# A change to a kernel

A Trainium2 kernel in raw Bass. Each change is traced through the code before it is run; then its result is given, and at the end why.

## The inputs

From the reference program:

~~~python
kernel_name = 'mk_flamingo_gated_d2_seqx_r8_421dc9'
~~~

The reference program's inputs, by name, type and shape:

~~~text
x: float32 [4, 256, 256]
ctx_1024: float32 [4, 256, 128]
mask_BxS2_bf1: bool [4, 256]
g_xattn: float32 [2]
g_ffn: float32 [2]
L0_xattn_in_proj_w: float32 [256, 128]
L0_xattn_conv_w: float32 [256, 1, 4]
L0_xattn_conv_b: float32 [256]
L0_xattn_x_proj_w: float32 [40, 256]
L0_xattn_dt_proj_w: float32 [256, 8]
L0_xattn_dt_proj_b: float32 [256]
L0_xattn_A_log: float32 [256, 16]
L0_xattn_D: float32 [256]
L0_ffn_gate_w: float32 [64, 256]
L0_ffn_wg: float32 [64, 256, 96]
L0_ffn_wu: float32 [64, 256, 96]
L0_ffn_wd: float32 [64, 96, 256]
L1_xattn_Wq: float32 [256, 2048]
L1_xattn_Wk: float32 [128, 1024]
L1_xattn_Wv: float32 [128, 1024]
L1_xattn_Wo: float32 [2048, 256]
L1_ffn_w1: float32 [1024, 256]
L1_ffn_b1: float32 [1024]
L1_ffn_ln_g: float32 [1024]
L1_ffn_ln_b: float32 [1024]
L1_ffn_w2: float32 [256, 1024]
L1_ffn_b2: float32 [256]
~~~

## The kernel

This version passes the check below. Parts that the changes do not touch are left out, as marked.

~~~python
from contextlib import ExitStack
import concourse.bass as bass
from concourse import mybir
ALU = mybir.AluOpType
ACT = mybir.ActivationFunctionType
AX = mybir.AxisListType
F32 = mybir.dt.float32
F32R = mybir.dt.float32r
BF16 = mybir.dt.bfloat16
I32 = mybir.dt.int32
U32 = mybir.dt.uint32
U8 = mybir.dt.uint8
P = 128
class Chain:
    def __init__(self, engine, sem):
        self.engine, self.sem, self.base, self.n = engine, sem, 0, 0
    def step(self, ins):
        self.n += 1
        ins.then_inc(self.sem, 1)
    def wait(self, back=0):
        self.engine.wait_ge(self.sem, self.base + self.n - back)
    def link(self, ins):
        self.step(ins)
        self.wait()
B, L, H, DM = 4, 256, 256, 128
NT = B * L // P
NS, NCONV, DTR = 16, 4, 8
DT = H // P
E, K, CAP, I = 64, 8, 64, 96
SLOTS = E * CAP
NH, NKV, DH = 16, 8, 128
FI = 1024
FT = FI // P
EPS = 1e-5
MAGIC = 12582912.0
GROUP = 4
RING = 4
NG = E // GROUP
NPAIR = E // 2
PAD = NCONV - 1
MASKED = -1e30
def build_program(nc, t, out):
    with ExitStack() as ctx:
        mamba_scope = ExitStack()
        def sb(name, shape, dt=F32, scope=ctx):
            return scope.enter_context(nc.sbuf_tensor(name, shape, dt))
        def sem(name):
            return ctx.enter_context(nc.semaphore(name))
        ps = ctx.enter_context(nc.psum_tensor("ps", [P, 8, 512], F32))
        xin = nc.dram_tensor("expert_in", (SLOTS, H), F32, kind="Internal").ap()
        eout = nc.dram_tensor("expert_out", (SLOTS + 1, H), F32, kind="Internal").ap()
# ... lines 52 to 55 left out
        before = sb("before", [P, P], BF16)
        mhalf = sb("mhalf", [P, 8])
        x = sb("x", [P, NT, H])
        xn = sb("xn", [P, NT, H])
        ctxT = sb("ctxT", [P, B, PAD + L])
        ctx_tm = sb("ctx_tm", [P, NT, DM])
        gates = sb("gates", [P, 4])
        tg = sb("tg", [P, 4])
        stats = sb("stats", [P, NT, 6])
        mv = sb("mv", [P, NT, 2])
        ve = sb("ve", [P, NT])
        rstd = sb("rstd", [P, NT])
        idx_s = sb("idx_s", [P, NT * K], I32)
        idx_g = sb("idx_g", [P, NT * K], I32)
        wv = sb("wv", [P, NT * K])
        mbias = sb("mbias", [P, B, L], BF16)
        alive = sb("alive", [P, B])
# ... lines 73 to 75 left out
        def msb(name, shape, dt=F32):
            return sb(name, shape, dt, mamba_scope)
# ... lines 78 to 127 left out
        mqk = [sb(f"mqk{k}", [P, NH, 2, DM], F32R) for k in range(2)]
        nvo = [sb(f"nvo{k}", [P, NH, H], F32R) for k in range(2)]
# ... lines 130 to 141 left out
        def psb(name, shape, dt=F32):
            return sb(name, shape, dt, prep_scope)
# ... lines 144 to 153 left out
        G = sb("G", [P, 2, K, H])
        xb = ebuf[:, 0:2 * H].rearrange("p (a h) -> p a h", a=2)
        mb = sb("mb", [P, L], BF16)
        spare = sb("spare", [P, 2])
        xnT3 = [sb(f"xnT3_{k}", [P, 2, L], F32R) for k in range(2)]
        cT = [sb(f"cT{k}", [P, L], F32R) for k in range(2)]
        cS = [sb(f"cS{k}", [P, 2, DM], F32R) for k in range(2)]
        qT = [sb(f"qT{k}", [P, 2, 2, L], F32R) for k in range(2)]
        sneg = ebuf[:, 2 * H:6 * H].rearrange("p (a b l) -> p a b l", a=2, b=2)
        smin = sb("smin", [P, 2, 2])
        pr = sb("pr", [P, 2, 2, L])
        psum_ = sb("psum_", [P, 2, 2])
        pinv = sb("pinv", [P, 2, 2])
        pn = sb("pn", [P, 2, 2, L])
# ... lines 168 to 214 left out
        sg_ready, hT_ready, down_done, eo_ready = sem("sg_ready"), sem("hT_ready"), sem("down_done"), sem("eo_ready")
        d_gath = [sem(f"d_gath{k}") for k in range(2)]
        combined, ve3_ready, rstd3_ready = sem("combined"), sem("ve3_ready"), sem("rstd3_ready")
        xn3_ready, xnT3_in_psum, xnT3_hi, xnT3_ready = (sem("xn3_ready"), sem("xnT3_in_psum"), sem("xnT3_hi"),
                                                        sem("xnT3_ready"))
        c_hi, c_ready = sem("c_hi"), sem("c_ready")
        q_done, q_hi, q_ready = sem("q_done"), sem("q_hi"), sem("q_ready")
        s_done, s_masked, p_exp, p_inv, p_ready = (sem("s_done"), sem("s_masked"), sem("p_exp"), sem("p_inv"),
                                                   sem("p_ready"))
        pT_in_psum, pT_hi, pT_ready = sem("pT_in_psum"), sem("pT_hi"), sem("pT_ready")
        av_done, o_hi, o_ready, o_added = sem("av_done"), sem("o_hi"), sem("o_ready"), sem("o_added")
        x3_ready = sem("x3_ready")
# ... lines 227 to 231 left out
        mb_ready = sem("mb_ready")
        f_hs1, f_steps = sem("f_hs1"), sem("f_steps")
        comb_steps, ln_steps, inv_steps = sem("comb_steps"), sem("ln_steps"), sem("inv_steps")
        block = ctx.enter_context(nc.Block())
        def bank(k):
            return ps[:, k, :]
        def cols(ap, a, b):
            return ap[:, a:b]
        @block.sync
# ... lines 241 to 283 left out
            def rows(p, j, wait):
                if wait is not None:
                    sp_.wait_ge(xeT_in_psum, wait)
                at = slice(P * p, P * p + P) if isinstance(p, int) else bass.ds(P * p, P)
                dma(xe[:, j % 4], xin[at]).then_inc(d_xe[j % 4], 16)
# ... lines 289 to 303 left out
            def store(c, k):
                sp_.wait_ge(f_out, c + 1)
                dst = out_rows[c] if isinstance(c, int) else \
                    out_rows[bass.ds(c, 1)].rearrange("a p h -> (a p) h")
                dma(dst, yb[:, k, :]).then_inc(d_out[k], 16)
# ... lines 309 to 316 left out
        def _(pool):
# ... lines 318 to 353 left out
            def put(p, j):
                pool.wait_ge(eo_ready, p + 1)
                at = slice(P * p, P * p + P) if isinstance(p, int) else bass.ds(P * p, P)
                pool.dma_start(eout[at], eo[:, j % 2]).then_inc(d_eo[j % 2], 16)
# ... lines 358 to 360 left out
            for k in range(2):
                pool.wait_ge(d_eo[k], 16 * (NPAIR // 2))
            pool.wait_ge(mn_ready, 2 * NKV)
            pool.wait_ge(wternT_ready, 4)
            for b in range(B):
                if b:
                    pool.wait_ge(combined, 2 * b)
                for cc in range(2):
                    for k in range(K):
                        at = (2 * b + cc) * K + k
                        nc.gpsimd.indirect_dma_start(
                            G[:, cc, k, :], None, eout, bass.IndirectOffsetOnAxis(ap=idx_g[:, at:at + 1], axis=0),
                            bounds_check=SLOTS, oob_is_err=False).then_inc(d_gath[cc], 16)
                pool.wait_ge(ve3_ready, b + 1)
                nc.gpsimd.tensor_tensor(rstd[:, 2 * b:2 * b + 2], ve[:, 2 * b:2 * b + 2], mhalf[:, 0:2], ALU.pow)\
                    .then_inc(rstd3_ready, 1)
                for i in range(NH * b, NH * b + NH):
                    pool.wait_ge(p_inv, i + 1)
                    if i > 1:
                        pool.wait_ge(pT_in_psum, i - 1)
                    for tt in range(2):
                        last = nc.gpsimd.tensor_scalar(pn[:, i % 2, tt, :], pr[:, i % 2, tt, :],
                                                       pinv[:, i % 2, tt:tt + 1], 1.0, ALU.mult, ALU.mult)
                    last.then_inc(p_ready, 1)
            with pool.Fori(0, NT) as c:
                for k, at in enumerate((0, 1, 2, 1)):
                    pool.wait_ge(f_ve, 4 * c + k + 1)
                    nc.gpsimd.tensor_tensor(fs[:, 4 + at:5 + at], fs[:, at:at + 1], mhalf[:, 0:1], ALU.pow)\
                        .then_inc(f_root, 1)
        @block.scalar
        def _(act):
            chain = Chain(act, act_steps)
            A = nc.scalar.activation
# ... lines 394 to 462 left out
            def turn(p, j):
                act.wait_ge(xeT_in_psum, p + 1)
                if not isinstance(p, int) or p > 1:
                    act.wait_ge(gu_done, p - 1)
                A(xeT[:, j % 2].rearrange("p a b -> p (a b)"), bank(j % 2)[:, 0:2 * P], ACT.Copy).then_inc(xeT_ready, 1)
            def gate(p, j):
                act.wait_ge(gu_done, p + 1)
                if not isinstance(p, int) or p > 1:
                    act.wait_ge(hT_ready, p - 1)
                A(sg[:, j % 2, :], ps[0:I, 2 + j % 2, 0:P], ACT.Silu).then_inc(sg_ready, 1)
# ... lines 473 to 484 left out
            def split_hi(b):
                if not isinstance(b, int) or b:
                    act.wait_ge(o_added, NH * b)
                src = ctxT[:, b, PAD:] if isinstance(b, int) else \
                    ctxT[:, bass.ds(b, 1), PAD:].rearrange("p a l -> p (a l)")
                A(cT[0][:], src, ACT.Copy).then_inc(c_hi, 1)
                A(cS[0][:], ctx_tm[:, bass.ds(2 * b, 2), :], ACT.Copy).then_inc(c_hi, 1)
                act.wait_ge(xnT3_in_psum, b + 1)
                A(xnT3[0][:].rearrange("p a b -> p (a b)"), bank(0), ACT.Copy).then_inc(xnT3_hi, 1)
            def q_high(b, hp):
                i = 8 * b + hp
                act.wait_ge(q_done, i + 1)
                if not isinstance(b, int) or b or hp > 1:
                    act.wait_ge(s_done, 2 * i - 2)
                A(qT[0][:, hp % 2].rearrange("p a b -> p (a b)"), bank(0), ACT.Copy).then_inc(q_hi, 1)
            def exps(b, h):
                i = NH * b + h
                act.wait_ge(s_masked, i + 1)
                if not isinstance(b, int) or b or h > 1:
                    act.wait_ge(p_ready, i - 1)
                for tt in range(2):
                    last = A(pr[:, h % 2, tt, :], sneg[:, h % 2, tt, :], ACT.Exp, scale=-1.0,
                             bias=smin[:, h % 2, tt:tt + 1], accum_out=psum_[:, h % 2, tt:tt + 1])
                last.then_inc(p_exp, 1)
            def pT_high(b, h):
                i = NH * b + h
                act.wait_ge(pT_in_psum, i + 1)
                if not isinstance(b, int) or b or h > 1:
                    act.wait_ge(av_done, i - 1)
                A(pT[0][:, h % 2].rearrange("p a b -> p (a b)"), bank(3 + h % 2), ACT.Copy).then_inc(pT_hi, 1)
            def o_high(b, h):
                i = NH * b + h
                act.wait_ge(av_done, i + 1)
                if not isinstance(b, int) or b or h > 1:
                    act.wait_ge(o_added, i - 1)
                A(oT[0][:, h % 2], bank(5)[:, 0:L], ACT.Copy).then_inc(o_hi, 1)
            def attend(b):
                split_hi(b)
                q_high(b, 0)
                for h in range(NH + 2):
                    if h % 2 == 1 and h // 2 + 1 < NH // 2:
                        q_high(b, h // 2 + 1)
                    if h < NH:
                        exps(b, h)
                    if 1 <= h <= NH:
                        pT_high(b, h - 1)
                    if h >= 2:
                        o_high(b, h - 2)
            attend(0)
            with act.Fori(1, B) as b:
                attend(b)
            def ffn(c, k):
                act.wait_ge(f_xn, c + 1)
                A(sqbuf[:, 0:H], xn[:, k, :], ACT.Square, accum_out=fs[:, 8:9]).then_inc(f_sq, 1)
                act.wait_ge(f_qT, c + 1)
                A(xqT, bank(0).bitcast(BF16)[:, 0:H], ACT.Copy).then_inc(f_qTr, 1)
                act.wait_ge(f_h, c + 1)
                A(hbuf[:, k, :], hbuf[:, k, :], ACT.Silu).then_inc(f_hs, 1)
                act.wait_ge(f_hs, c + 1)
                A(hbuf[:, k, :], hbuf[:, k, :], ACT.Gelu).then_inc(f_act, 1)
                act.wait_ge(f_hn, c + 1)
                A(sqbuf, hbuf[:, k, :], ACT.Square, accum_out=fs[:, 9:10]).then_inc(f_sq2, 1)
                act.wait_ge(f_hqT, c + 1)
                A(hqT, bank(3).bitcast(BF16), ACT.Copy).then_inc(f_hqTr, 1)
# ... lines 549 to 552 left out
        def _(pe):
# ... lines 554 to 745 left out
            def mm3(o, lhs, rhs, start, stop):
                pe.matmul(o, lhs[0], rhs[0], start=start, stop=False)
                pe.matmul(o, lhs[0], rhs[1], start=False, stop=False)
                return pe.matmul(o, lhs[1], rhs[0], start=False, stop=stop)
            def turn_xn3(b):
                pe.wait_ge(xn3_ready, b + 1)
                if not isinstance(b, int) or b:
                    pe.wait_ge(q_ready, 8 * b)
                else:
                    pe.wait_ge(eo_ready, NPAIR)
                for j in range(2):
                    for cc in range(2):
                        last = pe.transpose(ps[:, 0, L * j + P * cc:L * j + P * cc + P],
                                            xn[:, cc, P * j:P * j + P], ident[:])
                last.then_inc(xnT3_in_psum, 1)
            def queries(b, hp):
                i = 8 * b + hp
                if hp == 0:
                    pe.wait_ge(xnT3_ready, b + 1)
                else:
                    pe.wait_ge(q_ready, i)
                for hh in range(2):
                    for j in range(2):
                        last = mm3(ps[:, 0, L * hh:L * hh + L], [m[:, 2 * hp + hh, j, :] for m in mqk],
                                   [v[:, j, :] for v in xnT3], j == 0, j == 1)
                last.then_inc(q_done, 1)
            def scores(b, h):
                i = NH * b + h
                if h % 2 == 0:
                    pe.wait_ge(q_ready, 8 * b + h // 2 + 1)
                if h == 0:
                    pe.wait_ge(c_ready, b + 1)
                if not isinstance(b, int) or b or h > 1:
                    pe.wait_ge(s_masked, i - 1)
                for tt in range(2):
                    last = mm3(ps[:, 1 + h % 2, L * tt:L * tt + L],
                               [q[:, h // 2 % 2, h % 2, P * tt:P * tt + P] for q in qT], [v[:] for v in cT], True, True)
                last.then_inc(s_done, 1)
            def turn_p(b, h):
                i = NH * b + h
                pe.wait_ge(p_ready, i + 1)
                if not isinstance(b, int) or b or h > 1:
                    pe.wait_ge(pT_ready, i - 1)
                for st in range(2):
                    for tt in range(2):
                        last = pe.transpose(ps[:, 3 + h % 2, L * st + P * tt:L * st + P * tt + P],
                                            pn[:, h % 2, tt, P * st:P * st + P], ident[:])
                last.then_inc(pT_in_psum, 1)
            def values(b, h):
                i = NH * b + h
                pe.wait_ge(pT_ready, i + 1)
                if not isinstance(b, int) or b or h:
                    pe.wait_ge(o_ready, i)
                for st in range(2):
                    last = mm3(ps[:, 5, 0:L], [v[:, st, :] for v in cS], [v[:, h % 2, st, :] for v in pT],
                               st == 0, st == 1)
                last.then_inc(av_done, 1)
            def project(b, h):
                i = NH * b + h
                pe.wait_ge(o_ready, i + 1)
                if h == 0 and (not isinstance(b, int) or b):
                    pe.wait_ge(x3_ready, b)
                for tt in range(2):
                    last = mm3(ps[:, 6 + tt, 0:H], [v[:, h % 2, P * tt:P * tt + P] for v in oT],
                               [n[:, h, :] for n in nvo], h == 0, h == NH - 1)
                last.then_inc(o_added, 1)
            def attend(b):
                turn_xn3(b)
                queries(b, 0)
                for h in range(NH + 3):
                    if h < NH:
                        scores(b, h)
                    if h % 2 == 0 and h // 2 + 1 < NH // 2:
                        queries(b, h // 2 + 1)
                    if h >= 3:
                        project(b, h - 3)
                    if 2 <= h <= NH + 1:
                        values(b, h - 2)
                    if 1 <= h <= NH:
                        turn_p(b, h - 1)
            attend(0)
            with pe.Fori(1, B) as b:
                attend(b)
            def ffn(c):
                pe.wait_ge(f_q, c + 1)
                for j in range(2):
                    last = pe.transpose(bank(0).bitcast(BF16)[:, P * j:P * j + P], xq[:, P * j:P * j + P], identb[:])
                last.then_inc(f_qT, 1)
                pe.wait_ge(f_qTr, c + 1)
                for n in range(2):
                    for j in range(2):
                        last = pe.matmul(bank(1 + n), xqT[:, P * j:P * j + P], w1T[:, j, 512 * n:512 * n + 512],
                                         start=(j == 0), stop=(j == 1))
                last.then_inc(f_hs1, 1)
                pe.wait_ge(f_hq, c + 1)
                for j in range(FT):
                    last = pe.transpose(bank(3).bitcast(BF16)[:, P * j:P * j + P], hq[:, P * j:P * j + P], identb[:])
                last.then_inc(f_hqT, 1)
                pe.wait_ge(f_hqTr, c + 1)
                for j in range(FT):
                    last = pe.matmul(ps[:, 4, 0:H], hqT[:, P * j:P * j + P], w2T[:, j, :],
                                     start=(j == 0), stop=(j == FT - 1))
                last.then_inc(f_y, 1)
# ... lines 849 to 852 left out
        def _(dve):
            V = nc.vector
# ... lines 855 to 1050 left out
            def take_out(p, j):
                dve.wait_ge(down_done, p + 1)
                if not isinstance(p, int) or p > 1:
                    dve.wait_ge(d_eo[j % 2], 16 * (p // 2) if isinstance(p, int) else 8 * (p - j % 2))
                V.tensor_copy(eo[:, j % 2, :], ps[:, 4 + j % 2, 0:H]).then_inc(eo_ready, 1)
# ... lines 1056 to 1066 left out
            take_out(NPAIR - 1, 1)
            def hold():
                V.memset(spare[:, 0:1], 0.0)
            def combine(b):
                for cc in range(2):
                    c = 2 * b + cc
                    dve.wait_ge(d_gath[cc], 16 * K * (b + 1))
                    for k in range(K):
                        w = wv[:, c * K + k:c * K + k + 1] if isinstance(b, int) else wv[:, bass.ds(c * K + k, 1)]
                        if k == 0:
                            last = V.tensor_scalar(G[:, cc, 0, :], G[:, cc, 0, :], w, None, ALU.mult)
                        else:
                            dve.wait_ge(comb_steps, 8 * c + k)
                            last = V.scalar_tensor_tensor(G[:, cc, 0, :], G[:, cc, k, :], w, G[:, cc, 0, :],
                                                          ALU.mult, ALU.add)
                        last.then_inc(comb_steps, 1)
                    xc = x[:, bass.ds(c, 1), :].rearrange("p a h -> p (a h)")
                    dve.wait_ge(comb_steps, 8 * c + 8)
                    V.scalar_tensor_tensor(xb[:, cc, :], G[:, cc, 0, :], tg[:, 2:3], xc, ALU.mult, ALU.add)\
                        .then_inc(combined, 1)
                    dve.wait_ge(combined, c + 1)
                    V.bn_stats(stats[:, cc, :], xb[:, cc, :]).then_inc(ln_steps, 1)
                    dve.wait_ge(ln_steps, 2 * c + 1)
                    hold()
                    V.bn_aggr(mv[:, cc, :], stats[:, cc, :]).then_inc(ln_steps, 1)
                dve.wait_ge(ln_steps, 4 * b + 4)
                V.tensor_scalar(ve[:, bass.ds(2 * b, 2)], mv[:, 0:2, 1], EPS, None, ALU.add).then_inc(ve3_ready, 1)
                dve.wait_ge(rstd3_ready, b + 1)
                if isinstance(b, int) and b == 0:
                    dve.wait_ge(d_scat[0], 16 * 32)
                else:
                    dve.wait_ge(xnT3_in_psum, b)
                for cc in range(2):
                    c = 2 * b + cc
                    last = V.tensor_scalar(xn[:, cc, :], xb[:, cc, :], mv[:, cc, 0:1], rstd[:, bass.ds(c, 1)],
                                           ALU.subtract, ALU.mult)
                last.then_inc(xn3_ready, 1)
                V.tensor_copy(mb[:], mbias[:, bass.ds(b, 1), :].rearrange("p a l -> p (a l)")).then_inc(mb_ready, 1)
            def low(dst, src, hi, s):
                V.tensor_tensor(dst, src, hi.bitcast(F32), ALU.subtract).then_inc(s, 1)
            def split_lo(b):
                dve.wait_ge(c_hi, 2 * b + 2)
                V.tensor_tensor(cT[1][:], ctxT[:, bass.ds(b, 1), PAD:].rearrange("p a l -> p (a l)"),
                                cT[0][:].bitcast(F32), ALU.subtract)
                low(cS[1][:].rearrange("p a b -> p (a b)"),
                    ctx_tm[:, bass.ds(2 * b, 2), :].rearrange("p a b -> p (a b)"),
                    cS[0][:].rearrange("p a b -> p (a b)"), c_ready)
                dve.wait_ge(xnT3_hi, b + 1)
                low(xnT3[1][:].rearrange("p a b -> p (a b)"), bank(0), xnT3[0][:].rearrange("p a b -> p (a b)"),
                    xnT3_ready)
            def q_low(b, hp):
                dve.wait_ge(q_hi, 8 * b + hp + 1)
                if not isinstance(b, int) or b or hp > 1:
                    dve.wait_ge(s_done, 2 * (8 * b + hp) - 2)
                low(qT[1][:, hp % 2].rearrange("p a b -> p (a b)"), bank(0),
                    qT[0][:, hp % 2].rearrange("p a b -> p (a b)"), q_ready)
            def masked(b, h):
                i = NH * b + h
                dve.wait_ge(s_done, i + 1)
                if not isinstance(b, int) or b or h > 1:
                    dve.wait_ge(p_exp, i - 1)
                if h == 0:
                    dve.wait_ge(mb_ready, b + 1)
                hold()
                for tt in range(2):
                    last = V.tensor_tensor_reduce(sneg[:, h % 2, tt, :], ps[:, 1 + h % 2, L * tt:L * tt + L], mb[:],
                                                  -(DH ** -0.5), 3e38, ALU.add, ALU.min,
                                                  accum_out=smin[:, h % 2, tt:tt + 1])
                last.then_inc(s_masked, 1)
            def inverse(b, h):
                i = NH * b + h
                dve.wait_ge(p_exp, i + 1)
                if not isinstance(b, int) or b or h > 1:
                    dve.wait_ge(p_ready, i - 1)
                V.reciprocal(pinv[:, h % 2, :], psum_[:, h % 2, :]).then_inc(inv_steps, 1)
                dve.wait_ge(inv_steps, i + 1)
                V.tensor_scalar(pinv[:, h % 2, :], pinv[:, h % 2, :], alive[:, bass.ds(b, 1)], None, ALU.mult)\
                    .then_inc(p_inv, 1)
            def pT_low(b, h):
                i = NH * b + h
                dve.wait_ge(pT_hi, i + 1)
                if not isinstance(b, int) or b or h > 1:
                    dve.wait_ge(av_done, i - 1)
                low(pT[1][:, h % 2].rearrange("p a b -> p (a b)"), bank(3 + h % 2),
                    pT[0][:, h % 2].rearrange("p a b -> p (a b)"), pT_ready)
            def o_low(b, h):
                i = NH * b + h
                dve.wait_ge(o_hi, i + 1)
                if not isinstance(b, int) or b or h > 1:
                    dve.wait_ge(o_added, i - 1)
                low(oT[1][:, h % 2], bank(5)[:, 0:L], oT[0][:, h % 2], o_ready)
            def attend(b):
                combine(b)
                split_lo(b)
                q_low(b, 0)
                for h in range(NH + 2):
                    if h < NH:
                        masked(b, h)
                    if h % 2 == 1 and h // 2 + 1 < NH // 2:
                        q_low(b, h // 2 + 1)
                    if 1 <= h <= NH:
                        pT_low(b, h - 1)
                    if h < NH:
                        inverse(b, h)
                    if h >= 2:
                        o_low(b, h - 2)
                dve.wait_ge(o_added, NH * b + NH)
                for tt in range(2):
                    xc = x[:, bass.ds(2 * b + tt, 1), :].rearrange("p a h -> p (a h)")
                    last = V.scalar_tensor_tensor(xc, ps[:, 6 + tt, 0:H], tg[:, 1:2], xb[:, tt, :], ALU.mult, ALU.add)
                last.then_inc(x3_ready, 1)
            dve.wait_ge(mask_ready, 1)
            attend(0)
            with dve.Fori(1, B) as b:
                attend(b)
            dve.wait_ge(x3_ready, B)
            dve.wait_ge(xnT3_in_psum, B)
            dve.wait_ge(d_vec, 64)
# ... lines 1185 to 1196 left out
                def link(ins):
                    n[0] += 1
                    ins.then_inc(f_steps, 1)
                    dve.wait_ge(f_steps, per * c + n[0])
# ... lines 1201 to 1247 left out
def kernel(**inputs):
# ... lines 1249 to 1253 left out
    for name, value in inputs.items():
# ... lines 1255 to 1259 left out
        tensors[key] = nc.dram_tensor(f"in_{key}", a.shape, mybir.dt.from_np(a.dtype), kind="ExternalInput").ap()
    out = nc.dram_tensor("out_0", (B, L, H), F32, kind="ExternalOutput").ap()
# ... lines 1262 to 1265 left out
~~~

## The check

Each version is built for the chip and then run in the instruction-level simulator with its race detector on. The run must end, and the outputs must be finite and agree with the reference within bounds. A version can fail by a data race, a semaphore race, a deadlock, NaN or inf, wrong values, a read of memory that it has not written, or a refusal by the build. The simulator fills memory that was never written with NaN and refuses most reads of bytes that still belong to an earlier tile.

## Change 1, to the kernel above

~~~diff
--- before.py
+++ after.py
@@ -155,10 +155,14 @@
         xb = ebuf[:, 0:2 * H].rearrange("p (a h) -> p a h", a=2)
         mb = sb("mb", [P, L], BF16)
         spare = sb("spare", [P, 2])
+        spare_pool = sb("spare_pool", [P, 2])
+        idx_b = sb("idx_b", [P, 2 * K], I32)
+        ve3 = sb("ve3", [P, 2])
+        rstd3 = sb("rstd3", [P, 2])
         xnT3 = [sb(f"xnT3_{k}", [P, 2, L], F32R) for k in range(2)]
         cT = [sb(f"cT{k}", [P, L], F32R) for k in range(2)]
         cS = [sb(f"cS{k}", [P, 2, DM], F32R) for k in range(2)]
-        qT = [sb(f"qT{k}", [P, 2, 2, L], F32R) for k in range(2)]
+        qT = [sb(f"qT{k}", [P, 2, L], F32R) for k in range(2)]
         sneg = ebuf[:, 2 * H:6 * H].rearrange("p (a b l) -> p a b l", a=2, b=2)
         smin = sb("smin", [P, 2, 2])
         pr = sb("pr", [P, 2, 2, L])
@@ -218,6 +222,7 @@
         xn3_ready, xnT3_in_psum, xnT3_hi, xnT3_ready = (sem("xn3_ready"), sem("xnT3_in_psum"), sem("xnT3_hi"),
                                                         sem("xnT3_ready"))
         c_hi, c_ready = sem("c_hi"), sem("c_ready")
+        idx_here, cs_hi, cs_ready, x2_kept = sem("idx_here"), sem("cs_hi"), sem("cs_ready"), sem("x2_kept")
         q_done, q_hi, q_ready = sem("q_done"), sem("q_hi"), sem("q_ready")
         s_done, s_masked, p_exp, p_inv, p_ready = (sem("s_done"), sem("s_masked"), sem("p_exp"), sem("p_inv"),
                                                    sem("p_ready"))
@@ -233,6 +238,9 @@
         f_hs1, f_steps = sem("f_hs1"), sem("f_steps")
         comb_steps, ln_steps, inv_steps = sem("comb_steps"), sem("ln_steps"), sem("inv_steps")
         block = ctx.enter_context(nc.Block())
+        def wait_count(engine, s, n):
+            if not isinstance(n, int) or n > 0:
+                engine.wait_ge(s, n)
         def bank(k):
             return ps[:, k, :]
         def cols(ap, a, b):
@@ -362,26 +370,44 @@
                 pool.wait_ge(d_eo[k], 16 * (NPAIR // 2))
             pool.wait_ge(mn_ready, 2 * NKV)
             pool.wait_ge(wternT_ready, 4)
-            for b in range(B):
-                if b:
-                    pool.wait_ge(combined, 2 * b)
-                for cc in range(2):
-                    for k in range(K):
-                        at = (2 * b + cc) * K + k
-                        nc.gpsimd.indirect_dma_start(
-                            G[:, cc, k, :], None, eout, bass.IndirectOffsetOnAxis(ap=idx_g[:, at:at + 1], axis=0),
-                            bounds_check=SLOTS, oob_is_err=False).then_inc(d_gath[cc], 16)
+            def gather(b, cc, k):
+                if cc == 0 and k == 0:
+                    pool.wait_ge(idx_here, b + 1)
+                    nc.gpsimd.tensor_tensor(spare_pool[:], mhalf[:, 0:2], mhalf[:, 0:2], ALU.mult)
+                nc.gpsimd.indirect_dma_start(
+                    G[:, cc, k, :], None, eout,
+                    bass.IndirectOffsetOnAxis(ap=idx_b[:, cc * K + k:cc * K + k + 1], axis=0),
+                    bounds_check=SLOTS, oob_is_err=False).then_inc(d_gath[cc], 16)
+            def root3(b):
                 pool.wait_ge(ve3_ready, b + 1)
-                nc.gpsimd.tensor_tensor(rstd[:, 2 * b:2 * b + 2], ve[:, 2 * b:2 * b + 2], mhalf[:, 0:2], ALU.pow)\
+                nc.gpsimd.tensor_tensor(rstd3[:], ve3[:], mhalf[:, 0:2], ALU.pow)\
                     .then_inc(rstd3_ready, 1)
-                for i in range(NH * b, NH * b + NH):
-                    pool.wait_ge(p_inv, i + 1)
-                    if i > 1:
-                        pool.wait_ge(pT_in_psum, i - 1)
-                    for tt in range(2):
-                        last = nc.gpsimd.tensor_scalar(pn[:, i % 2, tt, :], pr[:, i % 2, tt, :],
-                                                       pinv[:, i % 2, tt:tt + 1], 1.0, ALU.mult, ALU.mult)
-                    last.then_inc(p_ready, 1)
+            def normalise(b, h):
+                i = NH * b + h
+                pool.wait_ge(p_inv, i + 1)
+                wait_count(pool, pT_in_psum, i - 1)
+                nc.gpsimd.tensor_tensor(pn[:, h % 2], pr[:, h % 2],
+                                        pinv[:, h % 2, :].unsqueeze(2).to_broadcast([P, 2, L]), ALU.mult)\
+                    .then_inc(p_ready, 1)
+            def attend(b, first, last):
+                for h in range(NH):
+                    if not last and h == 13:
+                        root3(b + 1)
+                    if not (first and h == 0):
+                        normalise(b, h - 1)
+                    if not last and h < K:
+                        for k in range(2):
+                            gather(b + 1, h // 4, 2 * (h % 4) + k)
+                if last:
+                    normalise(b, NH - 1)
+            for cc in range(2):
+                for k in range(K):
+                    gather(0, cc, k)
+            root3(0)
+            attend(0, True, False)
+            with pool.Fori(1, B - 1) as b:
+                attend(b, False, False)
+            attend(B - 1, False, True)
             with pool.Fori(0, NT) as c:
                 for k, at in enumerate((0, 1, 2, 1)):
                     pool.wait_ge(f_ve, 4 * c + k + 1)
@@ -482,26 +508,27 @@
                     turn(2 * r + j + 2, j)
                     gate(2 * r + j + 1, j + 1)
             gate(NPAIR - 1, 1)
-            def split_hi(b):
-                if not isinstance(b, int) or b:
-                    act.wait_ge(o_added, NH * b)
-                src = ctxT[:, b, PAD:] if isinstance(b, int) else \
-                    ctxT[:, bass.ds(b, 1), PAD:].rearrange("p a l -> p (a l)")
-                A(cT[0][:], src, ACT.Copy).then_inc(c_hi, 1)
-                A(cS[0][:], ctx_tm[:, bass.ds(2 * b, 2), :], ACT.Copy).then_inc(c_hi, 1)
+            def context_high(b):
+                wait_count(act, s_done, NH * b)
+                A(cT[0][:], ctxT[:, bass.ds(b, 1), PAD:].rearrange("p a l -> p (a l)"), ACT.Copy).then_inc(c_hi, 1)
+            def context_rows_high(b):
+                wait_count(act, av_done, NH * b)
+                A(cS[0][:], ctx_tm[:, bass.ds(2 * b, 2), :], ACT.Copy).then_inc(cs_hi, 1)
+            def norm_high(b):
                 act.wait_ge(xnT3_in_psum, b + 1)
                 A(xnT3[0][:].rearrange("p a b -> p (a b)"), bank(0), ACT.Copy).then_inc(xnT3_hi, 1)
-            def q_high(b, hp):
-                i = 8 * b + hp
+            def keep_x2(b):
+                act.wait_ge(combined, 2 * b + 2)
+                A(x[:, bass.ds(2 * b, 2), :], xb, ACT.Copy).then_inc(x2_kept, 1)
+            def q_high(b, h):
+                i = NH * b + h
                 act.wait_ge(q_done, i + 1)
-                if not isinstance(b, int) or b or hp > 1:
-                    act.wait_ge(s_done, 2 * i - 2)
-                A(qT[0][:, hp % 2].rearrange("p a b -> p (a b)"), bank(0), ACT.Copy).then_inc(q_hi, 1)
+                wait_count(act, s_done, i - 1)
+                A(qT[0][:, h % 2], bank(0)[:, 0:L], ACT.Copy).then_inc(q_hi, 1)
             def exps(b, h):
                 i = NH * b + h
                 act.wait_ge(s_masked, i + 1)
-                if not isinstance(b, int) or b or h > 1:
-                    act.wait_ge(p_ready, i - 1)
+                wait_count(act, p_ready, i - 1)
                 for tt in range(2):
                     last = A(pr[:, h % 2, tt, :], sneg[:, h % 2, tt, :], ACT.Exp, scale=-1.0,
                              bias=smin[:, h % 2, tt:tt + 1], accum_out=psum_[:, h % 2, tt:tt + 1])
@@ -509,30 +536,41 @@
             def pT_high(b, h):
                 i = NH * b + h
                 act.wait_ge(pT_in_psum, i + 1)
-                if not isinstance(b, int) or b or h > 1:
-                    act.wait_ge(av_done, i - 1)
+                wait_count(act, av_done, i - 1)
                 A(pT[0][:, h % 2].rearrange("p a b -> p (a b)"), bank(3 + h % 2), ACT.Copy).then_inc(pT_hi, 1)
             def o_high(b, h):
                 i = NH * b + h
                 act.wait_ge(av_done, i + 1)
-                if not isinstance(b, int) or b or h > 1:
-                    act.wait_ge(o_added, i - 1)
+                wait_count(act, o_added, i - 1)
                 A(oT[0][:, h % 2], bank(5)[:, 0:L], ACT.Copy).then_inc(o_hi, 1)
-            def attend(b):
-                split_hi(b)
-                q_high(b, 0)
-                for h in range(NH + 2):
-                    if h % 2 == 1 and h // 2 + 1 < NH // 2:
-                        q_high(b, h // 2 + 1)
+            def attend(b, first, last):
+                for h in range(NH + 3 if last else NH):
+                    if h == NH - 2 and not last:
+                        norm_high(b + 1)
+                    if h == 3 and not first:
+                        context_rows_high(b)
+                    if not (first and h < 2) and h < NH + 2:
+                        pT_high(b, h - 2)
+                    if h == NH - 1 and not last:
+                        context_high(b + 1)
+                    if not (first and h < 3):
+                        o_high(b, h - 3)
+                    if not (last and h + 2 >= NH):
+                        q_high(b, h + 2)
                     if h < NH:
                         exps(b, h)
-                    if 1 <= h <= NH:
-                        pT_high(b, h - 1)
-                    if h >= 2:
-                        o_high(b, h - 2)
-            attend(0)
-            with act.Fori(1, B) as b:
-                attend(b)
+                    if h == NH - 3 and not last:
+                        keep_x2(b + 1)
+            context_high(0)
+            context_rows_high(0)
+            norm_high(0)
+            keep_x2(0)
+            q_high(0, 0)
+            q_high(0, 1)
+            attend(0, True, False)
+            with act.Fori(1, B - 1) as b:
+                attend(b, False, False)
+            attend(B - 1, False, True)
             def ffn(c, k):
                 act.wait_ge(f_xn, c + 1)
                 A(sqbuf[:, 0:H], xn[:, k, :], ACT.Square, accum_out=fs[:, 8:9]).then_inc(f_sq, 1)
@@ -749,43 +787,38 @@
                 return pe.matmul(o, lhs[1], rhs[0], start=False, stop=stop)
             def turn_xn3(b):
                 pe.wait_ge(xn3_ready, b + 1)
-                if not isinstance(b, int) or b:
-                    pe.wait_ge(q_ready, 8 * b)
+                if isinstance(b, int) and b == 0:
+                    pe.wait_ge(eo_ready, NPAIR)
                 else:
-                    pe.wait_ge(eo_ready, NPAIR)
+                    pe.wait_ge(q_ready, NH * b)
                 for j in range(2):
                     for cc in range(2):
                         last = pe.transpose(ps[:, 0, L * j + P * cc:L * j + P * cc + P],
                                             xn[:, cc, P * j:P * j + P], ident[:])
                 last.then_inc(xnT3_in_psum, 1)
-            def queries(b, hp):
-                i = 8 * b + hp
-                if hp == 0:
-                    pe.wait_ge(xnT3_ready, b + 1)
-                else:
-                    pe.wait_ge(q_ready, i)
-                for hh in range(2):
-                    for j in range(2):
-                        last = mm3(ps[:, 0, L * hh:L * hh + L], [m[:, 2 * hp + hh, j, :] for m in mqk],
-                                   [v[:, j, :] for v in xnT3], j == 0, j == 1)
+            def queries(b, h):
+                i = NH * b + h
+                if h % NH == 0:
+                    pe.wait_ge(xnT3_ready, b + h // NH + 1)
+                wait_count(pe, q_ready, i)
+                for j in range(2):
+                    last = mm3(ps[:, 0, 0:L], [m[:, h % NH, j, :] for m in mqk],
+                               [v[:, j, :] for v in xnT3], j == 0, j == 1)
                 last.then_inc(q_done, 1)
             def scores(b, h):
                 i = NH * b + h
-                if h % 2 == 0:
-                    pe.wait_ge(q_ready, 8 * b + h // 2 + 1)
+                pe.wait_ge(q_ready, i + 1)
                 if h == 0:
                     pe.wait_ge(c_ready, b + 1)
-                if not isinstance(b, int) or b or h > 1:
-                    pe.wait_ge(s_masked, i - 1)
+                wait_count(pe, s_masked, i - 1)
                 for tt in range(2):
                     last = mm3(ps[:, 1 + h % 2, L * tt:L * tt + L],
-                               [q[:, h // 2 % 2, h % 2, P * tt:P * tt + P] for q in qT], [v[:] for v in cT], True, True)
+                               [q[:, h % 2, P * tt:P * tt + P] for q in qT], [v[:] for v in cT], True, True)
                 last.then_inc(s_done, 1)
             def turn_p(b, h):
                 i = NH * b + h
                 pe.wait_ge(p_ready, i + 1)
-                if not isinstance(b, int) or b or h > 1:
-                    pe.wait_ge(pT_ready, i - 1)
+                wait_count(pe, pT_ready, i - 1)
                 for st in range(2):
                     for tt in range(2):
                         last = pe.transpose(ps[:, 3 + h % 2, L * st + P * tt:L * st + P * tt + P],
@@ -794,8 +827,9 @@
             def values(b, h):
                 i = NH * b + h
                 pe.wait_ge(pT_ready, i + 1)
-                if not isinstance(b, int) or b or h:
-                    pe.wait_ge(o_ready, i)
+                if h == 0:
+                    pe.wait_ge(cs_ready, b + 1)
+                wait_count(pe, o_ready, i)
                 for st in range(2):
                     last = mm3(ps[:, 5, 0:L], [v[:, st, :] for v in cS], [v[:, h % 2, st, :] for v in pT],
                                st == 0, st == 1)
@@ -803,29 +837,33 @@
             def project(b, h):
                 i = NH * b + h
                 pe.wait_ge(o_ready, i + 1)
-                if h == 0 and (not isinstance(b, int) or b):
-                    pe.wait_ge(x3_ready, b)
+                if h == 0:
+                    wait_count(pe, x3_ready, b)
                 for tt in range(2):
                     last = mm3(ps[:, 6 + tt, 0:H], [v[:, h % 2, P * tt:P * tt + P] for v in oT],
-                               [n[:, h, :] for n in nvo], h == 0, h == NH - 1)
+                               [n[:, h % NH, :] for n in nvo], h % NH == 0, h % NH == NH - 1)
                 last.then_inc(o_added, 1)
-            def attend(b):
-                turn_xn3(b)
-                queries(b, 0)
-                for h in range(NH + 3):
+            def attend(b, first, last):
+                for h in range(NH + 4 if last else NH):
+                    if h == NH - 2 and not last:
+                        turn_xn3(b + 1)
+                    if not (first and h < 2) and h < NH + 2:
+                        turn_p(b, h - 2)
                     if h < NH:
                         scores(b, h)
-                    if h % 2 == 0 and h // 2 + 1 < NH // 2:
-                        queries(b, h // 2 + 1)
-                    if h >= 3:
-                        project(b, h - 3)
-                    if 2 <= h <= NH + 1:
-                        values(b, h - 2)
-                    if 1 <= h <= NH:
-                        turn_p(b, h - 1)
-            attend(0)
-            with pe.Fori(1, B) as b:
-                attend(b)
+                    if not (first and h < 3) and h < NH + 3:
+                        values(b, h - 3)
+                    if not (last and h + 2 >= NH):
+                        queries(b, h + 2)
+                    if not (first and h < 4):
+                        project(b, h - 4)
+            turn_xn3(0)
+            queries(0, 0)
+            queries(0, 1)
+            attend(0, True, False)
+            with pe.Fori(1, B - 1) as b:
+                attend(b, False, False)
+            attend(B - 1, False, True)
             def ffn(c):
                 pe.wait_ge(f_q, c + 1)
                 for j in range(2):
@@ -1067,64 +1105,72 @@
             take_out(NPAIR - 1, 1)
             def hold():
                 V.memset(spare[:, 0:1], 0.0)
-            def combine(b):
-                for cc in range(2):
-                    c = 2 * b + cc
+            def add_choice(b, cc, k):
+                c = 2 * b + cc
+                w = wv[:, bass.ds(c * K + k, 1)]
+                if k == 0:
                     dve.wait_ge(d_gath[cc], 16 * K * (b + 1))
-                    for k in range(K):
-                        w = wv[:, c * K + k:c * K + k + 1] if isinstance(b, int) else wv[:, bass.ds(c * K + k, 1)]
-                        if k == 0:
-                            last = V.tensor_scalar(G[:, cc, 0, :], G[:, cc, 0, :], w, None, ALU.mult)
-                        else:
-                            dve.wait_ge(comb_steps, 8 * c + k)
-                            last = V.scalar_tensor_tensor(G[:, cc, 0, :], G[:, cc, k, :], w, G[:, cc, 0, :],
-                                                          ALU.mult, ALU.add)
-                        last.then_inc(comb_steps, 1)
-                    xc = x[:, bass.ds(c, 1), :].rearrange("p a h -> p (a h)")
-                    dve.wait_ge(comb_steps, 8 * c + 8)
-                    V.scalar_tensor_tensor(xb[:, cc, :], G[:, cc, 0, :], tg[:, 2:3], xc, ALU.mult, ALU.add)\
-                        .then_inc(combined, 1)
-                    dve.wait_ge(combined, c + 1)
-                    V.bn_stats(stats[:, cc, :], xb[:, cc, :]).then_inc(ln_steps, 1)
-                    dve.wait_ge(ln_steps, 2 * c + 1)
-                    hold()
-                    V.bn_aggr(mv[:, cc, :], stats[:, cc, :]).then_inc(ln_steps, 1)
-                dve.wait_ge(ln_steps, 4 * b + 4)
-                V.tensor_scalar(ve[:, bass.ds(2 * b, 2)], mv[:, 0:2, 1], EPS, None, ALU.add).then_inc(ve3_ready, 1)
+                    last = V.tensor_scalar(G[:, cc, 0, :], G[:, cc, 0, :], w, None, ALU.mult)
+                else:
+                    dve.wait_ge(comb_steps, 8 * c + k)
+                    last = V.scalar_tensor_tensor(G[:, cc, 0, :], G[:, cc, k, :], w, G[:, cc, 0, :],
+                                                  ALU.mult, ALU.add)
+                last.then_inc(comb_steps, 1)
+            def add_experts(b, cc):
+                c = 2 * b + cc
+                xc = x[:, bass.ds(c, 1), :].rearrange("p a h -> p (a h)")
+                dve.wait_ge(comb_steps, 8 * c + 8)
+                if cc == 0:
+                    wait_count(dve, x2_kept, b)
+                V.scalar_tensor_tensor(xb[:, cc, :], G[:, cc, 0, :], tg[:, 2:3], xc, ALU.mult, ALU.add)\
+                    .then_inc(combined, 1)
+                dve.wait_ge(combined, c + 1)
+                V.bn_stats(stats[:, cc, :], xb[:, cc, :]).then_inc(ln_steps, 1)
+                dve.wait_ge(ln_steps, 2 * c + 1)
+                hold()
+                V.bn_aggr(mv[:, cc, :], stats[:, cc, :]).then_inc(ln_steps, 1)
+                if cc == 1:
+                    dve.wait_ge(ln_steps, 4 * b + 4)
+                    V.tensor_scalar(ve3[:], mv[:, 0:2, 1], EPS, None, ALU.add)\
+                        .then_inc(ve3_ready, 1)
+            def next_indices(b):
+                V.tensor_copy(idx_b[:], idx_g[:, bass.ds(2 * b * K, 2 * K)]).then_inc(idx_here, 1)
+            def norm3(b):
                 dve.wait_ge(rstd3_ready, b + 1)
                 if isinstance(b, int) and b == 0:
                     dve.wait_ge(d_scat[0], 16 * 32)
                 else:
                     dve.wait_ge(xnT3_in_psum, b)
                 for cc in range(2):
-                    c = 2 * b + cc
-                    last = V.tensor_scalar(xn[:, cc, :], xb[:, cc, :], mv[:, cc, 0:1], rstd[:, bass.ds(c, 1)],
+                    last = V.tensor_scalar(xn[:, cc, :], xb[:, cc, :], mv[:, cc, 0:1], rstd3[:, cc:cc + 1],
                                            ALU.subtract, ALU.mult)
                 last.then_inc(xn3_ready, 1)
-                V.tensor_copy(mb[:], mbias[:, bass.ds(b, 1), :].rearrange("p a l -> p (a l)")).then_inc(mb_ready, 1)
             def low(dst, src, hi, s):
                 V.tensor_tensor(dst, src, hi.bitcast(F32), ALU.subtract).then_inc(s, 1)
-            def split_lo(b):
-                dve.wait_ge(c_hi, 2 * b + 2)
-                V.tensor_tensor(cT[1][:], ctxT[:, bass.ds(b, 1), PAD:].rearrange("p a l -> p (a l)"),
-                                cT[0][:].bitcast(F32), ALU.subtract)
+            def batch_mask(b):
+                wait_count(dve, s_masked, NH * b)
+                V.tensor_copy(mb[:], mbias[:, bass.ds(b, 1), :].rearrange("p a l -> p (a l)")).then_inc(mb_ready, 1)
+            def context_low(b):
+                dve.wait_ge(c_hi, b + 1)
+                low(cT[1][:], ctxT[:, bass.ds(b, 1), PAD:].rearrange("p a l -> p (a l)"), cT[0][:], c_ready)
+            def context_rows_low(b):
+                dve.wait_ge(cs_hi, b + 1)
                 low(cS[1][:].rearrange("p a b -> p (a b)"),
                     ctx_tm[:, bass.ds(2 * b, 2), :].rearrange("p a b -> p (a b)"),
-                    cS[0][:].rearrange("p a b -> p (a b)"), c_ready)
+                    cS[0][:].rearrange("p a b -> p (a b)"), cs_ready)
+            def norm_low(b):
                 dve.wait_ge(xnT3_hi, b + 1)
                 low(xnT3[1][:].rearrange("p a b -> p (a b)"), bank(0), xnT3[0][:].rearrange("p a b -> p (a b)"),
                     xnT3_ready)
-            def q_low(b, hp):
-                dve.wait_ge(q_hi, 8 * b + hp + 1)
-                if not isinstance(b, int) or b or hp > 1:
-                    dve.wait_ge(s_done, 2 * (8 * b + hp) - 2)
-                low(qT[1][:, hp % 2].rearrange("p a b -> p (a b)"), bank(0),
-                    qT[0][:, hp % 2].rearrange("p a b -> p (a b)"), q_ready)
+            def q_low(b, h):
+                i = NH * b + h
+                dve.wait_ge(q_hi, i + 1)
+                wait_count(dve, s_done, i - 1)
+                low(qT[1][:, h % 2], bank(0)[:, 0:L], qT[0][:, h % 2], q_ready)
             def masked(b, h):
                 i = NH * b + h
                 dve.wait_ge(s_done, i + 1)
-                if not isinstance(b, int) or b or h > 1:
-                    dve.wait_ge(p_exp, i - 1)
+                wait_count(dve, p_exp, i - 1)
                 if h == 0:
                     dve.wait_ge(mb_ready, b + 1)
                 hold()
@@ -1136,49 +1182,78 @@
             def inverse(b, h):
                 i = NH * b + h
                 dve.wait_ge(p_exp, i + 1)
-                if not isinstance(b, int) or b or h > 1:
-                    dve.wait_ge(p_ready, i - 1)
+                wait_count(dve, p_ready, i - 1)
                 V.reciprocal(pinv[:, h % 2, :], psum_[:, h % 2, :]).then_inc(inv_steps, 1)
                 dve.wait_ge(inv_steps, i + 1)
-                V.tensor_scalar(pinv[:, h % 2, :], pinv[:, h % 2, :], alive[:, bass.ds(b, 1)], None, ALU.mult)\
-                    .then_inc(p_inv, 1)
+                V.tensor_scalar(pinv[:, h % 2, :], pinv[:, h % 2, :], alive[:, bass.ds(b + h // NH, 1)], None,
+                                ALU.mult).then_inc(p_inv, 1)
             def pT_low(b, h):
                 i = NH * b + h
                 dve.wait_ge(pT_hi, i + 1)
-                if not isinstance(b, int) or b or h > 1:
-                    dve.wait_ge(av_done, i - 1)
+                wait_count(dve, av_done, i - 1)
                 low(pT[1][:, h % 2].rearrange("p a b -> p (a b)"), bank(3 + h % 2),
                     pT[0][:, h % 2].rearrange("p a b -> p (a b)"), pT_ready)
             def o_low(b, h):
                 i = NH * b + h
                 dve.wait_ge(o_hi, i + 1)
-                if not isinstance(b, int) or b or h > 1:
-                    dve.wait_ge(o_added, i - 1)
+                wait_count(dve, o_added, i - 1)
                 low(oT[1][:, h % 2], bank(5)[:, 0:L], oT[0][:, h % 2], o_ready)
-            def attend(b):
-                combine(b)
-                split_lo(b)
-                q_low(b, 0)
-                for h in range(NH + 2):
+            def add_attention(b):
+                dve.wait_ge(o_added, NH * b + NH)
+                dve.wait_ge(x2_kept, b + 1)
+                for tt in range(2):
+                    xc = x[:, bass.ds(2 * b + tt, 1), :].rearrange("p a h -> p (a h)")
+                    last = V.scalar_tensor_tensor(xc, ps[:, 6 + tt, 0:H], tg[:, 1:2], xc, ALU.mult, ALU.add)
+                last.then_inc(x3_ready, 1)
+            def attend(b, first, last):
+                if not last:
+                    next_indices(b + 1)
+                for h in range(NH + 3 if last else NH):
+                    if h == NH - 2 and not last:
+                        norm_low(b + 1)
+                    if h == 3 and not first:
+                        context_rows_low(b)
+                    if h == 4 and not first:
+                        add_attention(b - 1)
+                    if not (first and h < 1) and h < NH + 1:
+                        inverse(b, h - 1)
+                    if not (first and h < 2) and h < NH + 2:
+                        pT_low(b, h - 2)
                     if h < NH:
                         masked(b, h)
-                    if h % 2 == 1 and h // 2 + 1 < NH // 2:
-                        q_low(b, h // 2 + 1)
-                    if 1 <= h <= NH:
-                        pT_low(b, h - 1)
-                    if h < NH:
-                        inverse(b, h)
-                    if h >= 2:
-                        o_low(b, h - 2)
-                dve.wait_ge(o_added, NH * b + NH)
-                for tt in range(2):
-                    xc = x[:, bass.ds(2 * b + tt, 1), :].rearrange("p a h -> p (a h)")
-                    last = V.scalar_tensor_tensor(xc, ps[:, 6 + tt, 0:H], tg[:, 1:2], xb[:, tt, :], ALU.mult, ALU.add)
-                last.then_inc(x3_ready, 1)
+                    if h == NH - 1 and not last:
+                        batch_mask(b + 1)
+                        context_low(b + 1)
+                    if not (first and h < 3):
+                        o_low(b, h - 3)
+                    if not (last and h + 2 >= NH):
+                        q_low(b, h + 2)
+                    if 5 <= h < 13 and not last:
+                        for k in range(2):
+                            add_choice(b + 1, (h - 5) // 4, 2 * ((h - 5) % 4) + k)
+                    if h in (9, 12) and not last:
+                        add_experts(b + 1, h // 12)
+                    if h == 13 and not last:
+                        norm3(b + 1)
+                if last:
+                    add_attention(b)
+            next_indices(0)
             dve.wait_ge(mask_ready, 1)
-            attend(0)
-            with dve.Fori(1, B) as b:
-                attend(b)
+            batch_mask(0)
+            for cc in range(2):
+                for k in range(K):
+                    add_choice(0, cc, k)
+                add_experts(0, cc)
+            norm3(0)
+            context_low(0)
+            context_rows_low(0)
+            norm_low(0)
+            q_low(0, 0)
+            q_low(0, 1)
+            attend(0, True, False)
+            with dve.Fori(1, B - 1) as b:
+                attend(b, False, False)
+            attend(B - 1, False, True)
             dve.wait_ge(x3_ready, B)
             dve.wait_ge(xnT3_in_psum, B)
             dve.wait_ge(d_vec, 64)
~~~

### Trace

1. The diff, in order.
- Buffers: adds `spare_pool`, `idx_b` (64 B), `ve3`, `rstd3`. `qT` loses a dimension: two tensors of 4 KiB per partition become two of 2 KiB.
- Semaphores: adds `idx_here`, `cs_hi`, `cs_ready`, `x2_kept`, and the helper `wait_count`.
- Pool: gathers take offsets from `idx_b`, batch b+1 is gathered during batch b, the root goes through `ve3`/`rstd3`, and one broadcast multiply writes `pn`.
- ACT: `split_hi` becomes `context_high`, `context_rows_high`, `norm_high`. `keep_x2` is new, and `q_high` runs per head.
- PE: queries per head in bank 0, the pipeline crosses batches, and `project` lags by four.
- DVE: `combine` is spread over heads 5 to 12, followed by `norm3`, `norm_low`, `batch_mask` and `add_attention(b - 1)` inside the next batch.
- Loops: all four engines peel batch 0 and batch 3, with `Fori(1, B - 1)` for batches 1 and 2.

2. Space and operands. `qT` frees 4 KiB; the new buffers add under 100 B. `pinv[:, h % 2, :].unsqueeze(2)` is [P,2,1], broadcast to [P,2,L], beside `pr[:, h % 2]` and `pn[:, h % 2]` of [P,2,L]. All are SBUF, so Pool may touch them. `tensor_copy` of I32 indices up to 6144 is exact, being below 2^24. Four semaphores are added to a total that is not fully printed, against the 256 on the core, of which some are reserved.

3. Can a gather overwrite `G` or use a stale `idx_b`? Pool waits `idx_here >= b + 1` before the first gather of b. The increment comes from `next_indices(b)`. For b=1 that is issued at the top of DVE `attend(0)`, after `add_experts(0, 1)` waited `combined >= 2`, so every read of G for batch 0 is complete. Before that copy rewrites `idx_b`, DVE has waited `d_gath[0] >= 128` and `d_gath[1] >= 128`, the full count of all 16 gathers. The Trainium skill's DMA page says only the full count means landed. For b=2 the waits are 256, passed at h=5 and h=9 of the previous batch. Increments of a later round cannot mix with an earlier wait, since the round starts only after `idx_here`. Closed. The writer of `idx_g` is in left-out lines.

4. Combine counts. At h=5..8, (h-5)//4 = 0 and k = 0..7; at h=9..12, cc=1. At h=9, choices (1,0) and (1,1) precede `add_experts(b + 1, 0)`. Its wait 8c+8 is met when comb_steps is already 8c+9 or more: the increments all come from DVE in order, and choice (1,1) waited 8(c+1)+1 itself. `h // 12` gives 0 at 9 and 1 at 12. `ln_steps` for c=2: 5 waited, then 6; c=3: 7, then 8, with 4b+4=8 at b=1. Exact.

5. Is `xb` overwritten while batch b still needs it? `add_attention` no longer reads `xb`; it reads `x`, filled by `keep_x2(b)`. That copy waits `combined >= 2b + 2`, so both reads of the old `x` rows are done. The next write of `xb`, `add_experts(b + 1, 0)`, waits `x2_kept >= b + 1`. `add_attention(b)` waits `x2_kept >= b + 1` before reading x. `norm3(b)` is earlier on DVE, whose queue is strict FIFO, and `xn3_ready` from it has been consumed on the way to the next batch's scores. The value is the same: psum*tg1 + xb.

6. `ve3` and `rstd3`. DVE rewrites `ve3` for b+1 only after `rstd3_ready >= b + 1`, taken in `norm3(b)`. Pool rewrites `rstd3` after `ve3_ready >= b + 2`, which DVE issues a batch after `norm3(b)`. `xn` is rewritten after `xnT3_in_psum >= b` in `norm3(b)`. Ordered both ways.

7. Bank 0 and `xnT3`/`qT`. Query i waits `q_ready >= i`; `q_low(i-1)` waited `q_hi`, so ACT and DVE are both done reading. `turn_xn3(1)` waits `q_ready >= 16`, all batch 0 queries evacuated. `norm_high(1)` overwrites `xnT3[0]` after that, so query 15's reads are done. Query (0,16) waits `xnT3_ready >= 2`: `b + h // NH + 1` = 0+1+1. `q_high(i)` writes slot i%2 after `s_done >= i-1`, meaning scores 0..i-2 are done, and score i-2 was that slot's last reader. Scores i waits `q_ready >= i+1`. No two parties meet in the bank.

8. The other banks at the batch edge. Head -1 in batch b is head 15 of b-1; `-1 % 2` = 1 equals `15 % 2`, and `-1 % NH` = 15 gives stop=True in `project`. `-1 // NH` = -1 selects `alive[b-1]`. Banks 6 and 7: `project(b, 0)` at PE h=4 waits `x3_ready >= b`, from `add_attention(b - 1)` at DVE h=4, which waits `o_added >= 16b`, met by `project(b, -1)` at PE h=3. Bank 5: `values(i)` waits `o_ready >= i`. Banks 3/4: turn i waits `pT_ready >= i-1`. Banks 1/2: score i waits `s_masked >= i-1`. All carry over intact.

9. `cT`, `cS`, `mb`. `context_high(1)` waits `s_done >= 16`. `context_low(1)` follows `masked(0, 15)`, which waited `s_done >= 16`; scores (1,0) wait `c_ready >= 2`. `context_rows_high(1)` at h=3 waits `av_done >= 16`, produced by `values(1, -1)` at PE h=2. `cS[1]` is written after `cs_hi`, hence after that same wait; `values(1, 0)` waits `cs_ready >= 2`. `mb` is copied after `s_masked >= 16`.

10. Softmax buffers. `pr` and `psum_` slot i%2 are rewritten after `p_ready >= i-1`; that normalise waited `p_inv`, so the reciprocal has read `psum_`. `pn` is rewritten after `pT_in_psum >= i-1`. `pinv` is rewritten after `p_ready >= i-1`. `sneg`/`smin` after `p_exp >= i-1`.

11. Deadlock in a middle step h. PE: T(h-2), S(h), V(h-3), Q(h+2), P(h-4). ACT: pTh(h-2), oh(h-3), qh(h+2), exp(h). DVE: inv(h-1), pTl(h-2), mask(h), ol(h-3), ql(h+2). Pool: norm(h-1). T needs norm from step h-1, S needs ql(h) from step h-2, V needs pTl(h-3) and ol(h-4), Q needs ql(h+1) from step h-1, P needs ol(h-4). PE thus depends only on earlier steps. ACT's pTh, oh and qh need PE of this step; exp(h) needs mask(h), which needs S(h) and, through pTl, only pTh(h-2), ACT's first item. ol and ql need ACT items before exp. Acyclic.

12. The special steps. DVE h=12 raises `ve3_ready`; Pool h=13 roots before normalise(12); DVE h=13 ends with `norm3`; PE h=14 starts with `turn_xn3`, ACT h=14 with `norm_high`, DVE h=14 with `norm_low`. The T(12) behind it needs inv(12) at DVE h=13. At h=3, `context_rows_high` waits PE step 2, DVE follows, and V(0) follows both. At h=4, `add_attention` waits PE step 3. Gathers for cc=0 are issued by Pool h=3, waited at DVE h=5; cc=1 by h=7, waited at h=9. No loop forms.

13. Last batch. PE range(20): T to 15 at h=17, V(15) at h=18, P(15) at h=19. ACT and DVE range(19): oh/ol(15) at h=18, inv(15) at h=16. Pool ends with `normalise(b, 15)`. Final counts are 64 heads and x3_ready 4, matching `dve.wait_ge(x3_ready, B)`. `xnT3_in_psum` reaches 4. First batch: h<2, h<3 and h<4 skips drop exactly the negative heads, and `wait_count` drops waits of zero or less.

14. The added Pool multiply into `spare_pool` has no reader, and its repeat for b+1 follows Pool's wait `idx_here >= b + 2`, which DVE raises only after `norm3(b)` waited for the root that Pool issued after the multiply. It reads `mhalf`, which Pool's root also reads.

15. Weighing: no fault was found. The riskiest new access is the early gather into `G` through the single `idx_b`, closed by `pool.wait_ge(idx_here, b + 1)` behind the full `d_gath` waits. Next comes the moved residual, closed by `wait_count(dve, x2_kept, b)`. Residual risk lies in unprinted lines, such as the ordering of the `idx_g` writer. The forecast is a pass.

Verdict before the run: it passes the check (chance of passing: 88 in 100).

### Result

The version passed the check.

## Why change 1 passed

A near version failed with a data race:

~~~text
RaceCondition: Single-core race (core 0)
WRITE(mb) without proper synchronization with prior op READ(mb) which is DVE instruction #662, but this WRITE is only synchronized with DVE instructions through #656.
Prior Instruction I-5916 : DVE TENSOR_TENSOR_REDUCE_ADD_MIN out=[dt.float32@ebuf_set+1280:[[2048, 128], [1, 256]], dt.float32@smin_set+3:[[4, 128], [1, 1]]] in=[dt.float32@ps_set+1280:[[4096, 128], [1, 256]], dt.bfloat16@mb_set:[[256, 128], [1, 256]], 300000000000000000000000000000000000000, -0.08838834764831845] isa_opcode=174 verify=True op_name=TENSOR_TENSOR_REDUCE_ADD_MIN rd1_en=True subdim=0 shape=CustomDveShape.TTSS imm2=0.0 row=1 perf_max=0 stateful=False 
[cut]
~~~

From that version to this one (the hunks that bear on the fault; 8 others are left out):

~~~diff
--- before.py
+++ after.py
@@ -1146,4 +1149,5 @@
                 V.tensor_tensor(dst, src, hi.bitcast(F32), ALU.subtract).then_inc(s, 1)
             def batch_mask(b):
+                wait_count(dve, s_masked, NH * b)
                 V.tensor_copy(mb[:], mbias[:, bass.ds(b, 1), :].rearrange("p a l -> p (a l)")).then_inc(mb_ready, 1)
             def context_low(b):
~~~

The risky place is `mb`, one buffer that every batch rewrites. At `h == NH - 1`, the DVE issues `masked(b, 15)`, whose two reduces read `mb`. It then goes straight to `batch_mask(b + 1)`, which overwrites `mb`. The line that keeps this right is `wait_count(dve, s_masked, NH * b)`. For batch 1 it waits for 16, the increment on the last reduce of head 15.

The near version lacks that line. Its message names a READ of `mb` by DVE #662, with the later WRITE synchronized only through #656. The printed read has `smin_set+3` and `ps_set+1280`, which is bank 2 column 256, so it is the `tt = 1` reduce of an odd head. That fits head 15. The printed part of the message gives the writer only as WRITE(mb); in the printed code the only line that writes `mb` is the `tensor_copy` in `batch_mask`.

The rule comes from the message: the detector does not take issue order on the DVE as synchronization, so the write needs a wait or an explicit drain covering the read.

Before the change, the copy sat in `combine(b)`. The previous batch had already ended with `dve.wait_ge(o_added, NH * b + NH)`, which is reached only through the masked scores. Moving the copy into the pipeline removed that cover.

The near version differs in eight other hunks too, which are not printed here. The printed part of the message names only `mb`. What the unguarded write would do on a chip was not run.

The trace in hindsight. The forecast was right. One number is false: step 2 puts the indices up to 6144, but `CAP` is 64, so `SLOTS = E * CAP` is 4096 (6144 is `E * I`). Its conclusion stands, since both are below 2^24. Step 9 closes the place where the near version broke: "`mb` is copied after `s_masked >= 16`", correct for batch 1. It gives this one sentence, while step 15 ranks the single `idx_b` as the riskiest access; no run shown tests that ranking. Step 12 leaves out `keep_x2(b + 1)` at h=13, which waits for `combined` raised by the DVE at h=9 and h=12, so no cycle arises there. Step 3 left the writer of `idx_g`, and step 2 the semaphore total, to unprinted lines. The pass settles both for the simulator and the build only. Steps 11 to 13, on the absence of a deadlock, are borne out by the run ending.

To carry over. When a per-batch copy into a single buffer moves from a drained batch boundary into a pipelined loop, check that a wait covers the last reader of the old contents, even when reader and writer are on the same engine.
